# A change to a kernel

A Trainium2 kernel in raw Bass. Each change is traced through the code before it is run; then its result is given, and at the end why.

## The inputs

From the reference program:

~~~python
kernel_name = 'mk_seq_postln_d1_jaxref_r4_c45933'
_drawn_inputs = setup_inputs
def setup_inputs(seed: int=0):
    np.random.seed(seed)
    _w = jnp.asarray
    def _L0_attn_setup():
        import jax, jax.numpy as jnp
        import numpy as np
        K_FACTOR = 0.5
        key = jax.random.key(seed)
        k1, k2, k3, k4 = jax.random.split(key, 4)
        B, S, H, I = (1, 512, 1024, 2752)
        x = jax.random.normal(k1, (B, S, H), dtype=jnp.float32)
        w_gate = jax.random.normal(k2, (I, H), dtype=jnp.float32) * 0.02
        w_up = jax.random.normal(k3, (I, H), dtype=jnp.float32) * 0.02
        w_down = jax.random.normal(k4, (H, I), dtype=jnp.float32) * 0.02
        return {'x': x, 'w_gate': w_gate, 'w_up': w_up, 'w_down': w_down}
    _L0_attn_in = _L0_attn_setup()
    def _L0_ffn_setup():
        import jax, jax.numpy as jnp
        import numpy as np
        LORA_SCALING = 1.0 / 2.0
        def _qlora_linear(x, wq, A, B):
            w = jnp.tile(wq, (1, 4))
            base = x @ w.T
            lora = x @ A.T @ B.T
            return base + lora * LORA_SCALING
        key = jax.random.key(seed)
        ks = jax.random.split(key, 10)
        d, h, r = (1024, 2752, 2)
        return {'x': jax.random.normal(ks[0], (16, 1, d), dtype=jnp.float32), 'w1q': jax.random.normal(ks[1], (h, d // 4), dtype=jnp.float32) * 0.02, 'a1': jax.random.normal(ks[2], (r, d), dtype=jnp.float32) * 0.02, 'b1': jax.random.normal(ks[3], (h, r), dtype=jnp.float32) * 0.02, 'w3q': jax.random.normal(ks[4], (h, d // 4), dtype=jnp.float32) * 0.02, 'a3': jax.random.normal(ks[5], (r, d), dtype=jnp.float32) * 0.02, 'b3': jax.random.normal(ks[6], (h, r), dtype=jnp.float32) * 0.02, 'w2q': jax.random.normal(ks[7], (d, h // 4), dtype=jnp.float32) * 0.02, 'a2': jax.random.normal(ks[8], (r, h), dtype=jnp.float32) * 0.02, 'b2': jax.random.normal(ks[9], (d, r), dtype=jnp.float32) * 0.02}
    _L0_ffn_in = _L0_ffn_setup()
    _d = {'L0_attn_x': _L0_attn_in['x'], 'L0_attn_w_gate': _L0_attn_in['w_gate'], 'L0_attn_w_up': _L0_attn_in['w_up'], 'L0_attn_w_down': _L0_attn_in['w_down'], 'L0_ffn_w1q': _L0_ffn_in['w1q'], 'L0_ffn_a1': _L0_ffn_in['a1'], 'L0_ffn_b1': _L0_ffn_in['b1'], 'L0_ffn_w3q': _L0_ffn_in['w3q'], 'L0_ffn_a3': _L0_ffn_in['a3'], 'L0_ffn_b3': _L0_ffn_in['b3'], 'L0_ffn_w2q': _L0_ffn_in['w2q'], 'L0_ffn_a2': _L0_ffn_in['a2'], 'L0_ffn_b2': _L0_ffn_in['b2']}
    _x0 = _d['L0_attn_x']
    _d['L0_attn_x'] = jax.random.normal(jax.random.fold_in(jax.random.key(seed), 1), (2, 1024, 1024), dtype=_x0.dtype)
    del _x0
    return _d
def setup_inputs(seed=0):
    import zlib
    import numpy as np
    out = dict(_drawn_inputs(seed))
    spreads = {}
    factors = {'L0_ffn_a1': 8.0,
     'L0_ffn_b1': 8.0,
     'L0_ffn_a3': 8.0,
     'L0_ffn_b3': 8.0,
     'L0_ffn_a2': 8.0,
     'L0_ffn_b2': 8.0}
    for name, (base, spread) in spreads.items():
        noise = np.random.default_rng([zlib.crc32(name.encode()), seed]).standard_normal(out[name].shape)
        drawn = base * np.exp(spread * noise) if base else spread * noise
        out[name] = jnp.asarray(drawn.astype(out[name].dtype))
    for name, factor in factors.items():
        out[name] = (out[name] * factor).astype(out[name].dtype)
    return out
~~~

## The kernel

This version passes the check below. Parts that the changes do not touch are left out, as marked.

~~~python
from contextlib import ExitStack
import concourse.bass as bass
from concourse import mybir
F32 = mybir.dt.float32
F32R = mybir.dt.float32r
I8 = mybir.dt.int8
I16 = mybir.dt.int16
I32 = mybir.dt.int32
ALU = mybir.AluOpType
ACT = mybir.ActivationFunctionType
AX = mybir.AxisListType
RMAX = bass.bass_isa.ReduceOp.max
P = 128
TOK, H, I = 2048, 1024, 2752
TB = 512
NB = TOK // TB
NT = TB // P
KH = H // P
CW = 344
NJ = I // CW
KEEP_FROM = I // 2
NC = -(-I // P)
# ... lines 23 to 26 left out
EPS = 1e-5
NG, ND, NU = NJ * KH // 2, 2 * NC, NJ * KH // 2
USED0, USEDB = NG + NU, NG + ND + NU
Q4 = 4
HQ = H // Q4
KQ = HQ // P
IQ = I // Q4
CQ = -(-IQ // P)
LASTQ = IQ - (CQ - 1) * P
R = 2
LORA = 0.5
STEPS = CQ * Q4
LR = 96
NW2, NW13 = 2 * CQ, 4 * CQ
USED2 = USED0 + USEDB * (NB - 1) + ND
def rows_in(c):
    return P if c < NC - 1 else LASTC
def rows_of(c):
    return P if c < CQ - 1 else LASTQ
class Steps:
    def __init__(self, eng, sem):
        self.eng, self.sem, self.base, self.n, self.outer = eng, sem, 0, 0, []
# ... lines 49 to 52 left out
    def done(self):
        self.eng.wait_ge(self.sem, self.base + self.n)
# ... lines 55 to 57 left out
    def loop(self, i, per):
        self.outer.append((self.base, self.n))
        self.base, self.n = self.base + self.n + i * per, 0
    def end(self, per, count):
        assert self.n == per, (self.n, per)
        base, n = self.outer.pop()
        self.base, self.n = base, n + per * count
def program(nc, xT, xtok, wg, wu, wd, w13, w13t, w2, a13, a2, b1, b3, b2, out):
    x1 = nc.dram_tensor("x1", (NB, P, NT, H), F32, kind="Internal").ap()
    with ExitStack() as ctx:
# ... lines 68 to 74 left out
        at = {"next": start}
        def sb(name, shape, dt, size, offset=None):
            n = size
            for d in shape[1:]:
                n *= d
            o = at["next"] if offset is None else offset
            if offset is None:
                at["next"] = -(-(o + n) // 32) * 32
                assert at["next"] <= start + room, (name, at["next"] - start)
            at[name] = o
            return nc.alloc_sbuf_tensor_at(name, shape, dt, offset=o)
        v = sb("v", [P, NT, I], F32, 4)
        hTh = sb("hTh", [P, NC, TB], F32R, 4)
        hTl = sb("hTl", [P, NC, TB], F32R, 4)
        xTh = sb("xTh", [P, KH, TB], F32R, 4)
        xTl = sb("xTl", [P, KH, TB], F32R, 4)
        wh = sb("wh", [P, 8 * CW], F32R, 4)
        wl = sb("wl", [P, 8 * CW], F32R, 4)
        x_in_place = sb("x_in_place", [P, KH, TB], F32, 4, offset=at["xTl"])
        w_in_place = sb("w_in_place", [P, 8 * CW], F32, 4, offset=at["wl"])
# ... lines 95 to 121 left out
        mv = sb("mv", [P, NT, 2], F32, 4)
        ve = sb("ve", [P, NT], F32, 4)
        mhalf = sb("mhalf", [P, NT], F32, 4)
        rstd = sb("rstd", [P, NT], F32, 4)
        nbias = sb("nbias", [P, NT], F32, 4)
        over = {"at": at["v"]}
        def put(name, shape, dt):
            n = 4
            for d in shape[1:]:
                n *= d
            o = over["at"]
            over["at"] = -(-(o + n) // 32) * 32
            return sb(name, shape, dt, 4, offset=o)
        w2h = put("w2h", [P, CQ, H], F32R)
        b13 = put("b13", [P, I], F32R)
        b2s = put("b2s", [P, H], F32R)
        a2s = put("a2s", [P, Q4, CQ, 2 * R], F32R)
        a2raw = put("a2raw", [P, Q4, CQ, R], F32)
        a13s = put("a13s", [P, KH, 2 * R], F32)
        keep = put("keep", [P, 2], F32)
        t2s = put("t2s", [P, TB], F32R)
        assert over["at"] <= at["hTh"]
        over["at"] = at["xTh"]
        w2l = put("w2l", [P, CQ, H], F32R)
        w2_in_place = sb("w2_in_place", [P, CQ, H], F32, 4, offset=at["w2l"])
# ... lines 147 to 174 stand in the diff
        assert over["at"] <= at["junkd"]
        banks = [bank(f"bank{i}") for i in range(8)]
        raw_in = [sem(f"raw_in{i}") for i in range(4)]
        x_raw = [sem(f"x_raw{i}") for i in range(KH)]
        x_hi, x_lo = sem("x_hi"), sem("x_lo")
        w2_raw = [sem(f"w2_raw{i}") for i in range(NW2)]
        w2_hi, w2_lo = sem("w2_hi"), sem("w2_lo")
        hi_done, lo_done, pe_used = sem("hi_done"), sem("lo_done"), sem("pe_used")
        g_done, g_freed = sem("g_done"), sem("g_freed")
        u_done, u_freed = sem("u_done"), sem("u_freed")
        t_done, t_hi, t_lo = sem("t_done"), sem("t_hi"), sem("t_lo")
# ... lines 186 to 188 left out
        x_in, ve_ready, rstd_ready, nb_ready, norm_done, x1_out = (
            sem("x_in"), sem("ve_ready"), sem("rstd_ready"), sem("nb_ready"), sem("norm_done"), sem("x1_out"))
        xa_in = [sem(f"xa_in{i}") for i in range(2)]
        small_in, b_zero, b_in, b_ready, a_ready, keep_ready = (
            sem("small_in"), sem("b_zero"), sem("b_in"), sem("b_ready"), sem("a_ready"), sem("keep_ready"))
# ... lines 194 to 198 left out
        qh_done, ql_done, e_done, e_evac, y_in, out_done = (
            sem("qh_done"), sem("ql_done"), sem("e_done"), sem("e_evac"), sem("y_in"), sem("out_done"))
        passed_dve, passed_pool, passed_pe, passed_sp = (
            sem("passed_dve"), sem("passed_pool"), sem("passed_pe"), sem("passed_sp"))
# ... lines 203 to 208 stand in the diff
            return 4 * base + 16 * (i // 4) + 16
        def free_g(i, b, first):
            return (used_base(b, first) + i - 4 + 1) if (i >= 4 or not first) else None
        def free_d(i, base):
            return base + i - 4 + 1
        def free_u(i, base, first):
            if first or i >= 4:
# ... lines 216 to 218 left out
        def _(sp):
            def load(slot, dst, src, free):
                if free is not None:
                    sp.wait_ge(pe_used, free)
                sp.sem_inc(passed_sp, 1)
                sp.dma_start(dst, src).then_inc(raw_in[slot], 16)
# ... lines 225 to 228 left out
            def load_head(b, base, first):
                for i in range(4):
                    for k in (2 * i, 2 * i + 1):
                        if not first:
                            sp.wait_ge(pe_used, base - 4 + i + 1)
                        sp.sem_inc(passed_sp, 1)
# ... lines 235 to 237 left out
            def load_gu(w, base):
                with sp.Fori(0, NJ // 2 - 1) as jj:
                    for i in range(4, 12):
                        load_gu_piece(w, 2 * jj + i // 4, i, base + 8 * jj + i - 3)
                for i in range(NG - 4, NG):
                    load_gu_piece(w, NJ - 1, i, base + i - 3)
            def load_u(base, first):
# ... lines 245 to 258 stand in the diff
            def x_tiles(b1, used):
                sp.wait_ge(pe_used, used)
                sp.sem_inc(passed_sp, 1)
                sp.dma_start(y[:, :, :], xtok[bass.ds(b1, 1), :, :, :].rearrange("o p t h -> (o p) t h"))\
                    .then_inc(x_in, 16)
# ... lines 264 to 266 left out
            with sp.Fori(1, NB) as b:
# ... lines 268 to 270 left out
                load_d(base + NG)
                x_tiles(b - 1, base + NG + 16)
                load_u(base + NG + ND, False)
            def load_w2():
                for d in range(NW2):
# ... lines 276 to 299 stand in the diff
                    sp.dma_start(xa[:, t % 2, :], x1[bass.ds(b, 1), :, t, :].rearrange("o p h -> (o p) h"))\
                        .then_inc(xa_in[t % 2], 16)
            def load_13(b, chunks):
                base = USED2 + NW13 * b
                for c in chunks:
                    first = isinstance(b, int) and b == 0
                    for i in range(4):
# ... lines 307 to 313 stand in the diff
                            sp.sem_inc(passed_sp, 1)
                            sp.wait_ge(hi_done, base + 4 * (c - 1) + i + 1)
                        sp.sem_inc(passed_sp, 1)
                        sp.dma_start(w13_in_place[:, s, 0:m], w13[c, w, k] if c < CQ - 1 else w13t[w, k])\
                            .then_inc(raw_in[i], 16)
            def load_y(b):
                sp.wait_ge(x1_out, 16 * NT * NB)
                if isinstance(b, int) and b == 0:
                    pass
                else:
                    sp.wait_ge(out_done, 16 * NT * b)
# ... lines 325 to 333 stand in the diff
                load_xa(b)
                load_13(b, range(1, CQ))
                load_y(b)
            sp.wait_ge(out_done, 16 * NT * NB)
        @block.gpsimd
        def _(pool):
            nc.gpsimd.memset(ident[:], 0.0).then_inc(pool_s, 1)
            pool.wait_ge(pool_s, 1)
            nc.gpsimd.affine_select(out=ident[:], in_=ident[:], compare_op=ALU.not_equal, fill=1.0, base=0,
                                    pattern=[[-1, P]], channel_multiplier=1).then_inc(consts, 1)
            nc.gpsimd.iota(iota8[:], pattern=[[1, 8]], base=0, channel_multiplier=0,
                           allow_small_or_imprecise_dtypes=True).then_inc(consts, 1)
            nc.gpsimd.memset(mhalf[:], -0.5).then_inc(pool_s, 1)
            pool.wait_ge(pool_s, 2)
            def less(hi, lo, landed, done):
                nc.gpsimd.tensor_tensor(lo, landed, hi.bitcast(F32), ALU.subtract).then_inc(done, 1)
            def low(n, hi, lo, landed):
                pool.wait_ge(hi_done, n + 1)
                less(hi, lo, landed, lo_done)
# ... lines 353 to 367 left out
            def low_d(base):
                def one(n, d, rows):
                    s = slice((d % 4) * 512, (d % 4 + 1) * 512)
                    low(n, wh[0:rows, s], wl[0:rows, s], w_in_place[0:rows, s])
                for d in range(4):
                    one(base + d, d, rows_in(NC - 1 - d // 2))
                with pool.Fori(1, ND // 4) as g:
                    for d in range(4):
                        one(base + 4 * g + d, d, P)
            def flagged(b):
                pool.wait_ge(bad_ready, b + 1)
                pool.sem_inc(passed_pool, 1)
                nc.gpsimd.partition_all_reduce(flag[:, 0:1], bad[:, 0:1], P, RMAX).then_inc(flag_ready, 1)
            def inv_std(b1):
                pool.wait_ge(ve_ready, b1 + 1)
                nc.gpsimd.tensor_tensor(rstd[:], ve[:], mhalf[:], ALU.pow).then_inc(rstd_ready, 1)
# ... lines 384 to 391 left out
            with pool.Fori(1, NB) as b:
                base = used_base(b, False)
                low_head(b, base)
                low_gu(base, 4)
                low_d(base + NG)
                flagged(b)
                base_u = base + NG + ND
                for i in range(4):
# ... lines 400 to 421 stand in the diff
            def steps_2(b, last):
                def low_h(m):
                    rows = rows_of(m // Q4)
                    pool.wait_ge(hh_done, STEPS * b + m + 1)
                    nc.gpsimd.tensor_tensor(h2l[0:rows, m % 2, :], h2[0:rows, m % 2, :],
                                            h2h[0:rows, m % 2, :].bitcast(F32), ALU.subtract).then_inc(hl_done, 1)
                def low_q(c):
                    rows = rows_of(c)
                    pool.wait_ge(qh_done, CQ * b + c + 1)
                    nc.gpsimd.tensor_tensor(hql[0:rows, c, :], fold[0:rows, :], hqh[0:rows, c, :].bitcast(F32),
                                            ALU.subtract).then_inc(ql_done, 1)
                for m in range(STEPS):
                    c, q = m // Q4, m % Q4
                    if c < CQ - 1:
                        low_13(b, c + 1, q)
                    elif not last:
                        low_13(b + 1, 0, q)
                    if m:
# ... lines 440 to 452 stand in the diff
        def _(act):
            st = Steps(act, act_s)
            def high(count, slot, hi, piece):
                act.wait_ge(raw_in[slot], count)
                nc.scalar.copy(hi, piece).then_inc(hi_done, 1)
# ... lines 458 to 464 left out
            def head(b, base, i):
                for k in (2 * i, 2 * i + 1):
                    act.wait_ge(x_raw[k], 16 * b + 16)
                    nc.scalar.copy(xTh[:, k, :], x_in_place[:, k, :]).then_inc(x_hi, 1)
                high_gu_piece(landed(base, i), i)
            def evac(b, j, p, base):
                for t in range(NT):
                    if t < NT - 1:
                        act.wait_ge(g_done, 3 * NJ * b + 3 * j + t + 1)
                    else:
                        act.wait_ge(pe_used, base + 4 * j + 4)
# ... lines 476 to 494 left out
            def search(b, piece):
                for r in range(ROUNDS):
                    act.wait_ge(probe, ROUNDS * b + r + 1)
                    for t in (2, 3):
                        for h in range(2):
                            st.done()
                            ins = nc.scalar.activation(junka[:, :], v[:, t, h * (I // 2):(h + 1) * (I // 2)], ACT.Sign,
                                                       bias=negt[:, t:t + 1], accum_out=ssum[:, t - 2, h:h + 1])
# ... lines 503 to 506 left out
                    act.sem_inc(signs, 1)
                    piece()
            def turned(b, j, p):
                for m, c in enumerate(SETS[j]):
                    act.wait_ge(t_done, NC * b + c + 1)
                    if c == YC and not (isinstance(b, int) and b == 0):
                        act.wait_ge(x1_out, 16 * NT * b)
                    rows = rows_in(c)
                    nc.scalar.copy(hTh[0:rows, c, :], banks[4 * p + m][0:rows, :]).then_inc(t_hi, 1)
            def up(b, base, given, behind, other=None):
                for i in range(given, 4):
                    high_gu_piece(landed(base, i), i)
                for j in range(NJ):
                    for i in range(4):
# ... lines 521 to 525 left out
                        elif n >= given:
                            high_gu_piece(landed(base, n), n)
                    if j == 2 and other is not None:
                        other()
# ... lines 530 to 541 stand in the diff
            for i in range(4):
                high_gu_piece(landed(NG, i), i)
            evac(0, NJ - 1, 1, 0)
# ... lines 545 to 558 left out
            with act.Fori(1, NB - 1) as b:
                st.loop(b - 1, 4 * ROUNDS)
                block_1(b, lambda i: head(b + 1, used_base(b + 1, False), i))
                st.end(4 * ROUNDS, NB - 2)
            last_d = used_base(NB, False)
            block_1(NB - 1, lambda i: high_d(last_d, i) if i < 3 else None)
# ... lines 565 to 576 stand in the diff
            def turned_x(b, t):
                act.wait_ge(x1t_done, NT * b + t + 1)
                if not (isinstance(b, int) and b == 0 and t == 0):
                    act.wait_ge(t1_done, NT * b + t)
                    act.wait_ge(l_fold, NT * b + t)
# ... lines 582 to 588 stand in the diff
                    if m >= 2:
                        act.wait_ge(t2_done, STEPS * b + m - 1)
                    nc.scalar.copy(h2h[0:rows, m % 2, :], h2[0:rows, m % 2, :]).then_inc(hh_done, 1)
                def high_q(c):
                    rows = rows_of(c)
                    act.wait_ge(f_done, CQ * b + c + 1)
                    nc.scalar.copy(hqh[0:rows, c, :], fold[0:rows, :]).then_inc(qh_done, 1)
                for m in range(STEPS):
                    c, q = m // Q4, m % Q4
                    if c < CQ - 1:
                        high_13(b, c + 1, q)
                    elif not last:
                        high_13(b + 1, 0, q)
                    rows = rows_of(c)
                    act.wait_ge(gg_done, STEPS * b + m + 1)
                    if m >= 2:
                        act.wait_ge(h_done, STEPS * b + m - 1)
                    nc.scalar.activation(sg[0:rows, m % 2, :], banks[2 * (m % 2)][0:rows, :], ACT.Silu).then_inc(s_done, 1)
                    if m:
# ... lines 608 to 628 stand in the diff
            st = Steps(dve, dve_s)
            es = Steps(dve, exact_s)
            EXACT = 2 + 31 * (5 + NT) + NT + 1 + NT * (1 + 7 * NJ)
            V = nc.vector
            dve.sem_inc(g_freed, 8)
            dve.sem_inc(u_freed, 8)
# ... lines 635 to 650 left out
            def say_probe():
                st.done()
                V.tensor_scalar(negt[:], tc[:, 0, :], -1.0, None, ALU.mult).then_inc(probe, 1)
# ... lines 654 to 772 left out
            def take_down(b1, used):
                dve.wait_ge(x_in, 16 * (b1 + 1))
                for n in range(2):
                    for t in range(NT):
                        if t < NT - 1:
                            dve.wait_ge(d_done, 6 * b1 + 3 * n + t + 1)
                        else:
                            dve.wait_ge(pe_used, used + ND - 1 + n)
# ... lines 781 to 795 stand in the diff
                                       op1=ALU.mult).then_inc(nb_ready, 1)
            def masked(b, j):
                for t in range(NT):
                    s, g = v[:, t, j * CW:(j + 1) * CW], sgn[:, t, j * CW:(j + 1) * CW]
                    st.done()
                    step(V.scalar_tensor_tensor(out=s, in0=s, scalar=tc[:, 0, t:t + 1], in1=s, op0=ALU.is_ge,
# ... lines 802 to 804 left out
            def take_up(b, used, bias=None):
                masked(b, 0)
                for j in range(NJ):
                    for t in range(NT):
# ... lines 809 to 812 left out
                        else:
                            dve.wait_ge(pe_used, used + 4 * j + 4)
                        V.tensor_tensor(s, banks[4 * (j % 2) + t][:, 0:CW], s, ALU.mult).then_inc(u_freed, 1)
# ... lines 816 to 819 left out
                    for m, c in enumerate(SETS[j]):
                        rows = rows_in(c)
                        dve.wait_ge(t_hi, NC * b + c + 1)
                        V.tensor_tensor(hTl[0:rows, c, :], banks[4 * (j % 2) + m][0:rows, :],
                                        hTh[0:rows, c, :].bitcast(F32), ALU.subtract).then_inc(t_lo, 1)
# ... lines 825 to 827 left out
            n0 = st.n
# ... lines 829 to 831 left out
            per = st.n - n0 + 3 * NT
            with dve.Fori(1, NB) as b:
                st.loop(b - 1, per)
                es.loop(b - 1, EXACT)
                one(b)
# ... lines 837 to 846 stand in the diff
                step(V.tensor_copy(a2s[p_, :, c_, 0:R], a2raw[p_, :, c_, :]))
            st.done()
            for p_, c_ in A2:
# ... lines 850 to 855 stand in the diff
                    dve.wait_ge(uu_done, STEPS * b)
                st.done()
                V.tensor_reduce(xf[:], x1T[:, :, :].rearrange("p (q h) t -> p h t q", q=Q4), AX.X, ALU.add)\
                    .then_inc(l_fold, 1)
                dve.wait_ge(l_fold, NT * b + t + 1)
                tt = slice(t * P, (t + 1) * P)
# ... lines 862 to 864 left out
            def low_rank_x(b):
# ... lines 866 to 876 left out
                dve.sem_inc(l_ready, 1)
            def steps_2(b):
                for m in range(STEPS):
                    c, q = m // Q4, m % Q4
                    rows = rows_of(c)
                    dve.wait_ge(uu_done, STEPS * b + m + 1)
                    dve.wait_ge(s_done, STEPS * b + m + 1)
                    if m >= 2:
                        dve.wait_ge(hl_done, STEPS * b + m - 1)
                    st.done()
                    V.tensor_tensor(h2[0:rows, m % 2, :], banks[2 * (m % 2) + 1][0:rows, :], sg[0:rows, m % 2, :],
                                    ALU.mult).then_inc(h_done, 1)
                    dve.wait_ge(h_done, STEPS * b + m + 1)
                    if q == 1:
                        if c:
                            dve.wait_ge(ql_done, CQ * b + c)
                        step(V.tensor_tensor(fold[0:rows, :], h2[0:rows, 0, :], h2[0:rows, 1, :], ALU.add))
                    elif q > 1:
                        st.done()
                        ins = V.tensor_tensor(fold[0:rows, :], fold[0:rows, :], h2[0:rows, m % 2, :], ALU.add)
                        if q == 3:
                            ins.then_inc(f_done, 1)
# ... lines 899 to 904 stand in the diff
                step(V.tensor_copy(t2s[0:n, :], banks[4][0:n, :]))
                step(V.tensor_copy(t2s[64:64 + n, :], banks[4][0:n, :]))
                st.done()
                V.tensor_tensor(t2s[32:32 + n, :], banks[4][0:n, :], t2s[0:n, :].bitcast(F32), ALU.subtract)\
                    .then_inc(t2_ready, 1)
            def take_out(b, t):
                if t == 0:
                    dve.wait_ge(y_in, 16 * (b + 1))
                for n in range(2):
                    dve.wait_ge(e_done, 2 * NT * b + 2 * t + n + 1)
                    s = y[:, t, n * 512:(n + 1) * 512]
                    V.tensor_tensor(s, banks[2 * (t % 2) + n][:, :], s, ALU.add).then_inc(e_evac, 1)
            dve.wait_ge(keep_ready, 5)
# ... lines 918 to 932 stand in the diff
                    fold_x(b + 1, t)
# ... lines 934 to 942 stand in the diff
                take_out(NB - 1, t)
            dve.wait_ge(e_evac, 2 * NT * NB)
            norm_sums(2 * NB - 1)
            norm_bias(2 * NB - 1)
        @block.tensor
        def _(pe):
# ... lines 949 to 953 left out
            def chunk(b, base, jj, q, done, first_waits, inside=None, takes_x=False):
                for i in range(4):
# ... lines 956 to 968 left out
                    ins.then_inc(pe_used, 1)
                    if i == 2 and inside is not None:
                        inside()
            def turn(b, j, p):
                pe.wait_ge(u_freed, 8 + 4 * NJ * b + 4 * (j + 1))
                pe.sem_inc(passed_pe, 1)
                for m, c in enumerate(SETS[j]):
# ... lines 976 to 979 left out
                    ins.then_inc(t_done, 1)
            def turned(b, j):
                pe.wait_ge(t_lo, NC * b + SETS[j][-1] + 1)
                pe.sem_inc(passed_pe, 1)
# ... lines 984 to 1053 left out
            def steps_2(b):
                base = USED2 + NW13 * b
                pe.wait_ge(l_ready, b + 1)
                def low_h(m, frees):
# ... lines 1058 to 1063 left out
                    if frees:
                        i1.then_inc(pe_used, 4)
                    nc.tensor.matmul(banks[4][0:2 * R, :], w, h2l[0:rows, m % 2, :], start=False,
                                     stop=m == STEPS - 1).then_inc(t2_done, 1)
                for m in range(STEPS):
                    c, q = m // Q4, m % Q4
                    rows = rows_of(c)
                    if q == 0:
                        pe.wait_ge(lo_done, base + 4 * c + 4)
                        pe.sem_inc(passed_pe, 1)
                    for i, (low_x, done) in enumerate(((lg, gg_done), (lu, uu_done))):
                        dst = banks[2 * (m % 2) + i][0:rows, :]
                        if m >= 2:
                            pe.wait_ge((s_done, h_done)[i], STEPS * b + m - 1)
                            pe.sem_inc(passed_pe, 1)
# ... lines 1079 to 1082 left out
                        nc.tensor.matmul(dst, b13[0:LR, mm], low_x[0:LR, :], start=False, stop=True).then_inc(done, 1)
# ... lines 1084 to 1087 left out
            def down_2(b, t):
                if t == 0:
                    pe.wait_ge(ql_done, CQ * (b + 1))
                    pe.sem_inc(passed_pe, 1)
                elif t >= 2:
                    pe.wait_ge(e_evac, 2 * NT * b + 2 * (t - 1))
                    pe.sem_inc(passed_pe, 1)
                tt = slice(t * P, (t + 1) * P)
                for n in range(2):
                    dst, w = banks[2 * (t % 2) + n][:, :], slice(n * 512, (n + 1) * 512)
# ... lines 1098 to 1101 left out
                    if t == 0 and n == 0:
                        pe.wait_ge(t2_ready, b + 1)
                        pe.sem_inc(passed_pe, 1)
                    nc.tensor.matmul(dst, t2s[0:LR, tt], b2s[0:LR, w], start=False, stop=True).then_inc(e_done, 1)
            pe.wait_ge(small_in, 16 * 9)
            pe.wait_ge(d_evac, 8 * NB)
            for t in range(NT):
                turn_x(0, t)
                low_rank(0, t)
            pe.wait_ge(b_ready, 4)
# ... lines 1112 to 1123 stand in the diff
def kernel(L0_attn_x, L0_attn_w_gate, L0_attn_w_up, L0_attn_w_down, L0_ffn_w1q, L0_ffn_a1, L0_ffn_b1, L0_ffn_w3q,
           L0_ffn_a3, L0_ffn_b3, L0_ffn_w2q, L0_ffn_a2, L0_ffn_b2):
    import numpy as np
    import concourse.bacc as bacc
    from concourse.bass_utils import run_bass_kernel_spmd as run
    x = np.asarray(L0_attn_x).reshape(TOK, H)
# ... lines 1130 to 1138 left out
    a13 = np.concatenate([np.asarray(L0_ffn_a1), np.asarray(L0_ffn_a3)]).reshape(2 * R, KH, P)
# ... lines 1140 to 1151 left out
~~~

## The check

Each version is built for the chip and then run in the instruction-level simulator with its race detector on. The run must end, and the outputs must be finite and agree with the reference within bounds. A version can fail by a data race, a semaphore race, a deadlock, NaN or inf, wrong values, a read of memory that it has not written, or a refusal by the build. The simulator fills memory that was never written with NaN and refuses most reads of bytes that still belong to an earlier tile.

## Change 1, to the kernel above

~~~diff
--- before.py
+++ after.py
@@ -147,28 +147,30 @@
         xa = put("xa", [P, 2, H], F32)
         assert over["at"] <= at["wh"]
         over["at"] = at["hTh"]
-        w13h = put("w13h", [P, 8, 512], F32R)
         x1T = put("x1T", [P, KH, P], F32)
         xf = put("xf", [P, KQ, P], F32)
+        th = put("th", [P, TB], F32R)
+        tl = put("tl", [P, TB], F32R)
+        w13h = put("w13h", [P, 8, 512], F32R)
         lg = put("lg", [P, TB], F32R)
-        lu = put("lu", [P, TB], F32R)
-        th = put("th", [P, TB], F32R)
         assert over["at"] <= at["y"]
         over["at"] = at["hTl"]
-        w13l = put("w13l", [P, 8, 512], F32R)
-        w13_in_place = sb("w13_in_place", [P, 8, 512], F32, 4, offset=at["w13l"])
         xsh = put("xsh", [P, KQ, TB], F32R)
         xsl = put("xsl", [P, KQ, TB], F32R)
-        tl = put("tl", [P, TB], F32R)
-        over_bt = over["at"]
         sg = put("sg", [P, 2, TB], F32)
         h2 = put("h2", [P, 2, TB], F32)
         h2h = put("h2h", [P, 2, TB], F32R)
         h2l = put("h2l", [P, 2, TB], F32R)
         fold = put("fold", [P, TB], F32)
+        lu = put("lu", [P, TB], F32R)
+        w13l = put("w13l", [P, 8, 512], F32R)
         assert over["at"] <= at["xTh"]
-        over["at"] = over_bt
+        w13_in_place = sb("w13_in_place", [P, 8, 512], F32, 4, offset=at["w13l"])
+        over["at"] = at["w13l"]
         braw = put("braw", [P, I + H], F32)
+        assert over["at"] <= at["xTh"]
+        def down_done_with(name, h):
+            return USED2 - ND + 2 * (NC - (at[name] - at[h]) // (TB * 4))
         over["at"] = at["wh"]
         hqh = put("hqh", [P, CQ, TB], F32R)
         hql = put("hql", [P, CQ, TB], F32R)
@@ -203,6 +205,7 @@
         exact_s = sem("exact_s")
         consts, dve_s, act_s, pool_s = sem("consts"), sem("dve_s"), sem("act_s"), sem("pool_s")
         block = ctx.enter_context(nc.Block())
+        LAST_D = USED2 - ND
         def used_base(b, first):
             return 0 if first else USED0 + USEDB * (b - 1)
         def landed(base, i):
@@ -245,14 +248,18 @@
                 for i in range(4):
                     load_gu_piece(wu, 0, i, free_u(i, base, first))
                 load_gu(wu, base)
-            def load_d(base, between=None):
+            def load_d(base, meanwhile=None):
                 def piece(c, d, free, rows=P):
                     s = slice(d % 4 * 512, (d % 4 + 1) * 512)
                     load(d % 4, w_in_place[0:rows, s], wd[bass.ds(c * P, rows), d % 2 * 512:(d % 2 + 1) * 512], free)
                 for d in range(4):
                     piece(NC - 1 - d // 2, d, free_d(d, base), rows_in(NC - 1 - d // 2))
-                if between is not None:
-                    between()
+                if meanwhile is not None:
+                    for d in range(4, ND):
+                        if d in meanwhile:
+                            meanwhile[d]()
+                        piece(NC - 1 - d // 2, d, base + d - 3)
+                    return
                 with sp.Fori(1, ND // 4) as g:
                     for d in range(4):
                         piece(NC - 1 - d // 2 - 2 * g, d, base + 4 * g + d - 3)
@@ -276,24 +283,24 @@
                     rows = rows_of(d // 2)
                     sp.dma_start(w2_in_place[0:rows, d // 2, (d % 2) * 512:(d % 2 + 1) * 512],
                                  w2[d // 2 * P:d // 2 * P + rows, (d % 2) * 512:(d % 2 + 1) * 512]).then_inc(w2_raw[d], 16)
-            load_d(used_base(NB, False), load_w2)
-            x_tiles(NB - 1, used_base(NB, False) + 16)
-            sp.wait_ge(t_done, NC * NB)
-            sp.dma_start(a13s[:, :, :], a13).then_inc(small_in, 16)
-            for q in range(Q4):
-                for c0, n in ((0, CQ - 1), (CQ - 1, 1)):
-                    rows = rows_of(c0)
-                    sp.dma_start(a2raw[0:rows, q, c0:c0 + n, :],
-                                 a2[q * IQ + c0 * P:q * IQ + c0 * P + n * rows, :].rearrange("(c p) r -> p c r", p=rows))\
-                        .then_inc(small_in, 16)
-            sp.wait_ge(b_zero, 1)
-            for g in range(3):
-                for i, (src, c0) in enumerate(((b1, 0), (b3, 0), (b2, I), (b2, I))):
-                    r0 = 32 * g + R * (i % 2)
-                    sp.dma_start(braw[r0:r0 + R, c0:c0 + src.shape[1]], src).then_inc(b_in, 16)
-            def load_xa(b):
+            def load_small():
+                sp.wait_ge(t_done, NC * NB)
+                sp.dma_start(a13s[:, :, :], a13).then_inc(small_in, 16)
+                for q in range(Q4):
+                    for c0, n in ((0, CQ - 1), (CQ - 1, 1)):
+                        rows = rows_of(c0)
+                        sp.dma_start(a2raw[0:rows, q, c0:c0 + n, :],
+                                     a2[q * IQ + c0 * P:q * IQ + c0 * P + n * rows, :]
+                                     .rearrange("(c p) r -> p c r", p=rows)).then_inc(small_in, 16)
+            def load_b():
+                sp.wait_ge(b_zero, 1)
+                for g in range(3):
+                    for i, (src, c0) in enumerate(((b1, 0), (b3, 0), (b2, I), (b2, I))):
+                        r0 = 32 * g + R * (i % 2)
+                        sp.dma_start(braw[r0:r0 + R, c0:c0 + src.shape[1]], src).then_inc(b_in, 16)
+            def load_xa(b, tiles=range(NT)):
                 sp.wait_ge(x1_out, 16 * NT * (b + 1))
-                for t in range(NT):
+                for t in tiles:
                     if t >= 2 or not (isinstance(b, int) and b == 0):
                         sp.wait_ge(x1t_done, NT * b + t - 1)
                     sp.sem_inc(passed_sp, 1)
@@ -307,7 +314,9 @@
                         w, k = i // 2, i % 2
                         s, m = (c % 2) * 4 + i, Q4 * rows_of(c)
                         if first and c < 2:
-                            sp.wait_ge(pe_used, USED2)
+                            if c == i == 0:
+                                sp.wait_ge(b_ready, 4)
+                                sp.wait_ge(pe_used, down_done_with("w13h", "hTh"))
                         else:
                             sp.wait_ge(pe_used, base + 4 * (c - 1))
                         if not (first and c == 0):
@@ -325,9 +334,11 @@
                 sp.sem_inc(passed_sp, 1)
                 sp.dma_start(y[:, :, :], x1[bass.ds(b, 1), :, :, :].rearrange("o p t h -> (o p) t h"))\
                     .then_inc(y_in, 16)
-            load_13(0, (0,))
-            load_xa(0)
-            load_13(0, range(1, CQ))
+            load_d(LAST_D, {4: load_w2, 5: load_small, 6: lambda: load_xa(0, (0, 1)), 22: load_b,
+                            24: lambda: x_tiles(NB - 1, LAST_D + 16)})
+            load_13(0, (0, 1))
+            load_xa(0, (2, 3))
+            load_13(0, range(2, CQ))
             load_y(0)
             with sp.Fori(1, NB) as b:
                 load_13(b, (0,))
@@ -400,22 +411,31 @@
                     low_gu_piece(base_u + i, i)
                 inv_std(b - 1)
                 low_gu(base_u, 4)
-            low_d(used_base(NB, False))
-            for d in range(NW2):
-                c, s, rows = d // 2, slice((d % 2) * 512, (d % 2 + 1) * 512), rows_of(d // 2)
-                pool.wait_ge(w2_hi, d + 1)
-                less(w2h[0:rows, c, s], w2l[0:rows, c, s], w2_in_place[0:rows, c, s], w2_lo)
-            inv_std(NB - 1)
-            nc.gpsimd.memset(keep[:], 1.0).then_inc(pool_s, 1)
-            pool.wait_ge(pool_s, 3)
-            nc.gpsimd.affine_select(out=keep[:, 0:1], in_=keep[:, 0:1], compare_op=ALU.is_ge, fill=0.0, base=R - 1,
-                                    pattern=[[0, 1]], channel_multiplier=-1).then_inc(keep_ready, 1)
-            nc.gpsimd.affine_select(out=keep[:, 1:2], in_=keep[:, 1:2], compare_op=ALU.is_ge, fill=0.0, base=-R,
-                                    pattern=[[0, 1]], channel_multiplier=1).then_inc(keep_ready, 1)
-            pool.wait_ge(pe_used, USED2)
-            nc.gpsimd.memset(braw[0:LR, :], 0.0).then_inc(b_zero, 1)
-            for i, z in enumerate((lg, lu, t2s)):
-                nc.gpsimd.memset(z[0:LR, :].bitcast(F32), 0.0).then_inc(keep_ready, 1)
+            for d in range(ND):
+                sl = slice((d % 4) * 512, (d % 4 + 1) * 512)
+                rows = rows_in(NC - 1 - d // 2)
+                low(LAST_D + d, wh[0:rows, sl], wl[0:rows, sl], w_in_place[0:rows, sl])
+                if d == 4:
+                    pool.wait_ge(t_done, NC * NB)
+                    nc.gpsimd.memset(keep[:], 1.0).then_inc(pool_s, 1)
+                    pool.wait_ge(pool_s, 3)
+                    nc.gpsimd.affine_select(out=keep[:, 0:1], in_=keep[:, 0:1], compare_op=ALU.is_ge, fill=0.0,
+                                            base=R - 1, pattern=[[0, 1]], channel_multiplier=-1).then_inc(keep_ready, 1)
+                    nc.gpsimd.affine_select(out=keep[:, 1:2], in_=keep[:, 1:2], compare_op=ALU.is_ge, fill=0.0,
+                                            base=-R, pattern=[[0, 1]], channel_multiplier=1).then_inc(keep_ready, 1)
+                    nc.gpsimd.memset(t2s[0:LR, :].bitcast(F32), 0.0).then_inc(keep_ready, 1)
+                if d == 19:
+                    pool.wait_ge(pe_used, down_done_with("braw", "hTl"))
+                    nc.gpsimd.memset(braw[0:LR, :], 0.0).then_inc(b_zero, 1)
+                if d == 28:
+                    pool.wait_ge(pe_used, max(down_done_with("lg", "hTh"), down_done_with("lu", "hTl")))
+                    nc.gpsimd.memset(lg[0:LR, :].bitcast(F32), 0.0).then_inc(keep_ready, 1)
+                    nc.gpsimd.memset(lu[0:LR, :].bitcast(F32), 0.0).then_inc(keep_ready, 1)
+                if d >= ND - NW2:
+                    e = d - (ND - NW2)
+                    c, sl, rows = e // 2, slice((e % 2) * 512, (e % 2 + 1) * 512), rows_of(e // 2)
+                    pool.wait_ge(w2_hi, e + 1)
+                    less(w2h[0:rows, c, sl], w2l[0:rows, c, sl], w2_in_place[0:rows, c, sl], w2_lo)
             def low_13(b, c, i):
                 s, m = (c % 2) * 4 + i, Q4 * rows_of(c)
                 low(USED2 + NW13 * b + 4 * c + i, w13h[:, s, 0:m], w13l[:, s, 0:m], w13_in_place[:, s, 0:m])
@@ -440,13 +460,15 @@
                         low_h(m - 1)
                     if q == 0 and c:
                         low_q(c - 1)
+                    if m == 5:
+                        inv_std(NB + b - 1)
                 low_h(STEPS - 1)
                 low_q(CQ - 1)
             for i in range(4):
                 low_13(0, 0, i)
-            with pool.Fori(0, NB - 1) as b:
+            steps_2(0, False)
+            with pool.Fori(1, NB - 1) as b:
                 steps_2(b, False)
-                inv_std(NB + b)
             steps_2(NB - 1, True)
             inv_std(2 * NB - 1)
         @block.scalar
@@ -530,12 +552,16 @@
             def norm(b1, n, dst, sent):
                 act.wait_ge(nb_ready, n + 1)
                 for t in range(NT):
-                    nc.scalar.activation(y[:, t, :], y[:, t, :], ACT.Identity, scale=rstd[:, t:t + 1],
-                                         bias=nbias[:, t:t + 1]).then_inc(norm_done, 1)
+                    norm_tile(t)
                 for t in range(NT):
-                    act.wait_ge(norm_done, NT * n + t + 1)
-                    act.dma_start(dst[bass.ds(b1, 1), :, t, :].rearrange("o p h -> (o p) h"), y[:, t, :])\
-                        .then_inc(sent, 16)
+                    send_tile(n, t, b1, dst, sent)
+            def norm_tile(t):
+                nc.scalar.activation(y[:, t, :], y[:, t, :], ACT.Identity, scale=rstd[:, t:t + 1],
+                                     bias=nbias[:, t:t + 1]).then_inc(norm_done, 1)
+            def send_tile(n, t, b1, dst, sent):
+                act.wait_ge(norm_done, NT * n + t + 1)
+                act.dma_start(dst[bass.ds(b1, 1), :, t, :].rearrange("o p h -> (o p) h"), y[:, t, :])\
+                    .then_inc(sent, 16)
             for i in range(4):
                 head(0, 0, i)
             gate(0, 0, True)
@@ -565,12 +591,17 @@
             turned(NB - 1, NJ - 1, 1)
             for d in range(3, ND):
                 high_d(last_d, d)
-            act.wait_ge(t_done, NC * NB)
-            for d in range(NW2):
-                c, s, rows = d // 2, slice((d % 2) * 512, (d % 2 + 1) * 512), rows_of(d // 2)
-                act.wait_ge(w2_raw[d], 16)
-                nc.scalar.copy(w2h[0:rows, c, s], w2_in_place[0:rows, c, s]).then_inc(w2_hi, 1)
-            norm(NB - 1, NB - 1, x1, x1_out)
+                if d == 29:
+                    act.wait_ge(b_in, 16 * 12)
+                    nc.scalar.mul(b13[0:LR, :], braw[0:LR, 0:I], LORA).then_inc(b_ready, 1)
+                    nc.scalar.mul(b2s[0:LR, :], braw[0:LR, I:I + H], LORA).then_inc(b_ready, 1)
+                if d >= ND - NW2 - 2 and d < ND - 2:
+                    e = d - (ND - NW2 - 2)
+                    if e == 0:
+                        act.wait_ge(t_done, NC * NB)
+                    c, sl, rows = e // 2, slice((e % 2) * 512, (e % 2 + 1) * 512), rows_of(e // 2)
+                    act.wait_ge(w2_raw[e], 16)
+                    nc.scalar.copy(w2h[0:rows, c, sl], w2_in_place[0:rows, c, sl]).then_inc(w2_hi, 1)
             def high_13(b, c, i):
                 s, m = (c % 2) * 4 + i, Q4 * rows_of(c)
                 high(4 * (USED2 + NW13 * b) + 16 * (c + 1), i, w13h[:, s, 0:m], w13_in_place[:, s, 0:m])
@@ -582,7 +613,7 @@
                 for i in range(2):
                     nc.scalar.copy(x1T[:, 4 * i:4 * i + 4, :].rearrange("p k t -> p (k t)"), banks[5 + i][:, :])\
                         .then_inc(x1t_ready, 1)
-            def steps_2(b, last):
+            def steps_2(b, last, before):
                 def high_h(m):
                     rows = rows_of(m // Q4)
                     act.wait_ge(h_done, STEPS * b + m + 1)
@@ -608,21 +639,27 @@
                         high_h(m - 1)
                     if q == 0 and c:
                         high_q(c - 1)
+                    t = (m - 8) // 2
+                    if m == 8:
+                        act.wait_ge(nb_ready, NB + b)
+                    if 0 <= t < NT and m % 2 == 0:
+                        norm_tile(t)
+                    elif 0 <= t < NT:
+                        send_tile(NB + b - 1, t, *before)
                 high_h(STEPS - 1)
                 high_q(CQ - 1)
             for i in range(4):
                 high_13(0, 0, i)
             for t in range(NT):
                 turned_x(0, t)
-            act.wait_ge(b_in, 16 * 12)
-            nc.scalar.mul(b13[0:LR, :], braw[0:LR, 0:I], LORA).then_inc(b_ready, 1)
-            nc.scalar.mul(b2s[0:LR, :], braw[0:LR, I:I + H], LORA).then_inc(b_ready, 1)
-            with act.Fori(0, NB - 1) as b:
-                steps_2(b, False)
+            steps_2(0, False, (NB - 1, x1, x1_out))
+            for t in range(NT):
+                turned_x(1, t)
+            with act.Fori(1, NB - 1) as b:
+                steps_2(b, False, (b - 1, out, out_done))
                 for t in range(NT):
                     turned_x(b + 1, t)
-                norm(b, NB + b, out, out_done)
-            steps_2(NB - 1, True)
+            steps_2(NB - 1, True, (NB - 2, out, out_done))
             norm(NB - 1, 2 * NB - 1, out, out_done)
         @block.vector
         def _(dve):
@@ -781,15 +818,15 @@
                         s = y[:, t, n * 512:(n + 1) * 512]
                         V.tensor_tensor(s, banks[2 * t + n][:, :], s, ALU.add).then_inc(d_evac, 1)
                 dve.wait_ge(d_evac, 8 * (b1 + 1))
-                norm_sums(b1)
-            def norm_sums(n):
-                for t in range(NT):
+            def norm_sums(n, tiles=range(NT)):
+                for t in tiles:
                     for i in range(2):
                         step(V.bn_stats(stats[:, t, i, :], y[:, t, i * 512:(i + 1) * 512]))
                     st.done_apart(passed_dve)
                     step(V.bn_aggr(mv[:, t, :], stats[:, t, :, :].rearrange("p n s -> p (n s)")))
-                st.done()
-                V.tensor_scalar(ve[:], mv[:, :, 1], EPS, None, ALU.add).then_inc(ve_ready, 1)
+                if tiles[-1] == NT - 1:
+                    st.done()
+                    V.tensor_scalar(ve[:], mv[:, :, 1], EPS, None, ALU.add).then_inc(ve_ready, 1)
             def norm_bias(n):
                 dve.wait_ge(rstd_ready, n + 1)
                 V.scalar_tensor_tensor(out=nbias[:], in0=mv[:, :, 0], scalar=-1.0, in1=rstd[:], op0=ALU.mult,
@@ -837,10 +874,9 @@
                 es.end(EXACT, NB - 1)
                 used = used_base(b, False)
                 take_down(b - 1, used + NG)
+                norm_sums(b - 1)
                 take_up(b, used + NG + ND, b - 1)
                 st.end(per, NB - 1)
-            take_down(NB - 1, used_base(NB, False))
-            norm_bias(NB - 1)
             dve.wait_ge(small_in, 16 * 9)
             A2 = [(slice(0, P), slice(0, CQ - 1)), (slice(0, LASTQ), slice(CQ - 1, CQ))]
             for p_, c_ in A2:
@@ -850,6 +886,12 @@
                 for q in range(Q4):
                     V.tensor_tensor(a2s[p_, q, c_, R:2 * R], a2raw[p_, q, c_, :], a2s[p_, q, c_, 0:R].bitcast(F32),
                                     ALU.subtract).then_inc(a_ready, 1)
+            dve.wait_ge(b_ready, 2)
+            V.scalar_tensor_tensor(out=b13[64:LR, :], in0=braw[64:LR, 0:I], scalar=LORA,
+                                   in1=b13[64:LR, :].bitcast(F32), op0=ALU.mult, op1=ALU.subtract).then_inc(b_ready, 1)
+            V.scalar_tensor_tensor(out=b2s[64:LR, :], in0=braw[64:LR, I:I + H], scalar=LORA,
+                                   in1=b2s[64:LR, :].bitcast(F32), op0=ALU.mult, op1=ALU.subtract).then_inc(b_ready, 1)
+            take_down(NB - 1, LAST_D)
             def fold_x(b, t):
                 dve.wait_ge(x1t_ready, 2 * (NT * b + t + 1))
                 if t == 0 and not (isinstance(b, int) and b == 0):
@@ -899,6 +941,10 @@
                             dve.wait_ge(f_done, CQ * b + c + 1)
                         else:
                             step(ins)
+                    if 1 <= m <= NT:
+                        norm_sums(NB + b - 1, [m - 1])
+                    if m == 7:
+                        norm_bias(NB + b - 1)
             def low_rank_h(b):
                 n = 2 * R
                 dve.wait_ge(t2_done, STEPS * (b + 1))
@@ -918,15 +964,7 @@
             for t in range(NT):
                 fold_x(0, t)
             low_rank_x(0)
-            dve.wait_ge(b_ready, 2)
-            V.scalar_tensor_tensor(out=b13[64:LR, :], in0=braw[64:LR, 0:I], scalar=LORA,
-                                   in1=b13[64:LR, :].bitcast(F32), op0=ALU.mult, op1=ALU.subtract).then_inc(b_ready, 1)
-            V.scalar_tensor_tensor(out=b2s[64:LR, :], in0=braw[64:LR, I:I + H], scalar=LORA,
-                                   in1=b2s[64:LR, :].bitcast(F32), op0=ALU.mult, op1=ALU.subtract).then_inc(b_ready, 1)
-            n0 = st.n
-            SB = 2 * 6 + 2 + 8 + 2 * NT + 3 * NT
-            with dve.Fori(0, NB - 1) as b:
-                st.loop(b, SB)
+            def block_2(b):
                 steps_2(b)
                 low_rank_h(b)
                 for t in range(NT):
@@ -934,9 +972,13 @@
                     take_out(b, t)
                 dve.wait_ge(e_evac, 2 * NT * (b + 1))
                 low_rank_x(b + 1)
-                norm_sums(NB + b)
-                norm_bias(NB + b)
-                st.end(SB, NB - 1)
+            n0 = st.n
+            block_2(0)
+            per = st.n - n0
+            with dve.Fori(1, NB - 1) as b:
+                st.loop(b - 1, per)
+                block_2(b)
+                st.end(per, NB - 2)
             steps_2(NB - 1)
             low_rank_h(NB - 1)
             for t in range(NT):
@@ -1112,12 +1154,15 @@
             pe.wait_ge(a_ready, 2 * Q4)
             pe.wait_ge(keep_ready, 5)
             pe.wait_ge(w2_lo, NW2)
-            with pe.Fori(0, NB - 1) as b:
+            def block_2(b):
                 steps_2(b)
                 for t in range(NT):
                     turn_x(b + 1, t)
                     down_2(b, t)
                     low_rank(b + 1, t)
+            block_2(0)
+            with pe.Fori(1, NB - 1) as b:
+                block_2(b)
             steps_2(NB - 1)
             for t in range(NT):
                 down_2(NB - 1, t)
~~~

### Trace

1. Hunks in order.
 - Layout: `th`, `tl`, `w13h`, `lg` are moved over `hTh`, and `lu`, `w13l`, `braw` over `hTl`; `down_done_with` is new.
 - `LAST_D = USED2 - ND`.
 - `load_d` gets `meanwhile`, an unrolled last down projection with other loads between its pieces.
 - SP: `load_small` and `load_b` become functions, and `load_xa` gets `tiles`.
 - `load_13`: for `first and c < 2` the wait `pe_used >= USED2` becomes `b_ready >= 4` plus a lower `pe_used`, at `c == i == 0` only.
 - SP call order: `load_13(0, (0, 1))`, `load_xa(0, (2, 3))`, then the rest.
 - Pool: unrolled down with the memsets of `keep`, `t2s`, `braw`, `lg`, `lu` and the w2 low parts inside; `inv_std` moves to m == 5.
 - ACT: `norm` is split, b13/b2s and w2h copies move into the down loop, and `steps_2` takes `before`.
 - DVE: `norm_sums` by tile, the b13/b2s corrections earlier, norm work inside `steps_2`, and `block_2`.
 - PE: block 0 is peeled.

2. Layout in bytes. A chunk of `hTh` or `hTl` is 2048, so each is 22 * 2048 = 45056. Over `hTh`: x1T 0-4096, xf to 5120, th to 7168, tl to 9216, w13h to 25600, lg to 27648. The passing `x_tiles` waits for 16 down pieces (chunks 21..14), which fits `y` starting at chunk 14, byte 28672, though its definition is left out. Over `hTl`: xsh 4096, xsl 8192, sg 12288, h2 16384, h2h 20480, h2l 24576, fold 26624, lu 28672, w13l 45056. That ends exactly at `xTh`, and the assert holds. `braw` takes 3776 * 4 = 15104 from 28672. Space is sufficient.

3. Are the freed counts right? Piece d uses chunk 21 - d//2, so 2(22 - k) pieces free chunks k and up. w13h: 9216//2048 = 4, giving LAST_D+36, whose last piece 35 is chunk 4. braw: 14, giving +16. lg: 12, giving +20; lu: 13, giving +18. Each count frees the whole tensor, and the memset of lg/lu waits for the larger. As memory, these overlays are ordered.

4. Loads inside the down. At d = 4 SP has passed `free_d(3, base)` = LAST_D, so all up matmuls are over and xTh/xTl are free for w2 (24576) and xa (8192), together exactly 32768. `load_small` waits `t_done, NC * NB`, which closes the v region. The x1 read of block 0 needs 64 on `x1_out`; ACT's `turned` of chunk `YC` in the last block waited on x1_out for 192 before the down could run, so that wait is settled.

5. Can the interleaving deadlock? SP at d = 22 waits `b_zero`; pool gives it after piece 19 and pe_used LAST_D+16, and pieces up to 21 are issued. ACT at d = 29 waits `b_in` 192, issued at SP's d = 22. Pool at d = 32+e waits `w2_hi` e+1, which ACT makes at d = 30+e. DVE waits `b_ready` 2 before `take_down`; the PE down does not depend on that in the printed lines. `keep_ready`: 2 selects + t2s + lg + lu = 5. No cycle here.

6. b13 is written on ACT at d = 29, before ACT's own `t_done` wait at d = 30. Is v still being transposed? `b_in` comes from DMAs that SP issued after its `t_done` wait, so the order carries over. Later braw is overwritten by w13_in_place only after `b_ready` 4, which follows both ACT reads and both DVE reads.

7. Now the semaphore of the first w13 loads. Down piece d goes through `load(d % 4, ...)`, which increments `raw_in[d % 4]`, after `pe_used >= LAST_D + d - 3`. The last ones are:
 - d = 40 on raw_in[0] after LAST_D+37;
 - d = 41 on raw_in[1] after +38;
 - d = 42 on raw_in[2] after +39;
 - d = 43 on raw_in[3] after +40.
 In the down loop each slot is reused only when the piece four back is consumed, so its increments have arrived.

8. What orders `load_13(0, (0, 1))` behind them? For c = 0, i = 0 the waits are `b_ready, 4` and `pe_used` LAST_D+36. The latter is weaker than the +40 already passed. For i = 1, 2, 3 there is none. The hi_done wait is under `if not (first and c == 0)`, so it is skipped. SP then issues `.then_inc(raw_in[i], 16)` for i = 0..3. The guaranteed state is pe_used LAST_D+40, meaning pieces 0..39 consumed. Pieces 40..43 need not have landed.

9. Does `b_ready` help? ACT signals it after piece 29, and DVE straight after that; both may precede the landing of piece 40. `x_tiles` at d = 24 is earlier still. Nothing printed makes SP wait for hi_done of piece 40 or pe_used LAST_D+41. The old text had `sp.wait_ge(pe_used, USED2)`, that is LAST_D+44, which covered all four.

10. Consequence on raw_in[0]: let V be its total before piece 40. ACT waits for V+16 to copy piece 40. The DMA of piece 40 and the w13 DMA of c = 0, i = 0 can both be in flight, each giving 16. The Trainium skill's page on DMA says that a DMA completes as up to 16 separate increments, that two DMAs in flight on one semaphore can fill each other's count, and that same-queue issue gives no completion order. ACT's wait can thus be met by different increments while part of the down weights is missing. The same holds for raw_in[1..3]. The destinations differ (wh/wl area against w13l), so the semaphore is the fault met here, ahead of any memory overlap.

11. c = 1 has `hi_done` base+i+1, so those loads come after the c = 0 copies: sound. Remaining tiles `load_xa(0, (2, 3))` wait x1t_done 1 and 2, which close the reuse of xa and of xa_in.

12. Norm inside `steps_2(0)`: DVE m = 1..4 sums, pool m = 5 `inv_std(3)` on ve_ready 4, DVE m = 7 `norm_bias(3)`, ACT m = 8 on nb_ready 4. ACT issues its m = 8 Silu before that wait, so DVE is not held up. Sends fall at m = 9, 11, 13, 15. `load_y(0)` waits 256 on x1_out after the w13 loads through c = 5, and the next block's c = 0 load is needed only from m = 20. A middle block b = 1 sends block 0's output likewise before `load_y(1)` wants out_done 64; the last sends b = NB-2 and then runs `norm`. No cycle.

13. Weighing: layout, overlay counts, norm schedule and waits between engines hold as far as the lines print. The remaining fault is the lost order on raw_in[0..3] at the seam between the last down pieces and the first w13 pieces. It is a missing order on every schedule, so the detector should report it whatever the timing. The forecast is a semaphore race at ACT's wait for piece 40 or one of its three successors.

Verdict before the run: it fails with a semaphore race (chance of passing: 9 in 100).

### Result

The version failed with a semaphore race.

~~~text
SemaphoreRace: SP (I-945) increments semaphore 100:raw_in0 from 1728 to 1744 and is not ordered after Activation (I-3972)'s wait for it >= 1728, which can be met by SP (I-932) (incremented it to 1728) and also by this update: on hardware the wait may pass after either.
~~~

## Trying a fix

Steps 7 to 10 found this fault. SP's increment to 1728 on `raw_in0` (I-932) is down piece 40; I-945, the first w13 load, raises it to 1744 unordered against Activation's wait (I-3972). SP must first see that piece's copy; slots 1 to 3 need the same.

~~~diff
--- before.py
+++ after.py
@@ -320,7 +320,6 @@
                         else:
                             sp.wait_ge(pe_used, base + 4 * (c - 1))
-                        if not (first and c == 0):
-                            sp.sem_inc(passed_sp, 1)
-                            sp.wait_ge(hi_done, base + 4 * (c - 1) + i + 1)
+                        sp.sem_inc(passed_sp, 1)
+                        sp.wait_ge(hi_done, base + 4 * (c - 1) + i + 1)
                         sp.sem_inc(passed_sp, 1)
                         sp.dma_start(w13_in_place[:, s, 0:m], w13[c, w, k] if c < CQ - 1 else w13t[w, k])\
~~~

For c = 0 the added wait is `hi_done` at USED2 - 4 + i + 1, which is LAST_D + 40 + i + 1: the copy of the last down piece on slot i. It follows Activation's wait, so all four slots are ordered. Those copies need only loads already issued, so no cycle appears, and no layout changes. The risk is a second fault in the moved normalisation or overlays that this one hid. Chance of passing: 80 in 100.

The patched version passed the check.

The pass confirms that no `raw_in` slot is now raised ahead of ACT's wait for its last down piece, and the new wait closes no cycle in the simulator; the patched version was not run on a chip. The patch cures the fault. Each of the four first loads gives up its overlap with the landing and copy of the last down piece on its own slot. The shared semaphore does not require the wait for the copy, although the fix text says that SP must first see it: order after the piece's landing, that is after the increments that ACT's wait counts, would also be safe. The early start against `USED2` stays.

## Why change 1 failed

The rule that decides the case is that two DMAs in flight on one semaphore can fill each other's count, as the Trainium skill's page on DMA states; a DMA's increment that a wait for another DMA's increment did not count is safe only when it is ordered after that wait or after the increments that the wait counted.

Before the change, `sp.wait_ge(pe_used, USED2)`, that is `LAST_D` + 44, gave the order: PE had used all four last pieces, so ACT had passed its waits and copied them. On a chip ACT could copy piece 40 before it has fully landed, so harm is possible there; not run.

The trace in hindsight. Steps 7 to 10 decided it and hold. V in step 10 is 1712, so "V+16" is the 1728 of the message. The result settles step 9: `b_ready` does not order these loads. The pass of the patched version bears out, in the simulator, the overlay counts of step 3 and the schedules without a cycle in steps 5 and 12. Step 2 leaned on the left-out placement of `y`, and step 5 on left-out PE down lines.

To carry over. When a phase's first loads are moved ahead of a full wait on the previous phase, check the DMA semaphores they share as well as the memory: each slot's next increment must be ordered after its last consumer's wait or after the increments that this wait counts.
